# A change to a kernel

A Trainium2 kernel in raw Bass. Each change is traced through the code before it is run; then its result is given, and at the end why.

## The inputs

From the reference program:

~~~python
kernel_name = 'mk_seq_preln_d2_jaxref_r8_4b84d8'
~~~

The reference program's inputs, by name, type and shape:

~~~text
L0_attn_in_features: float32 [16, 256, 128]
L0_attn_Wq: float32 [128, 128]
L0_attn_Wk: float32 [128, 128]
L0_attn_Wv: float32 [128, 128]
L0_attn_Wo: float32 [128, 128]
L0_ffn_router_w: float32 [128, 8]
L0_ffn_router_b: float32 [8]
L0_ffn_w1: float32 [8, 128, 512]
L0_ffn_b1: float32 [8, 512]
L0_ffn_w2: float32 [8, 512, 128]
L0_ffn_b2: float32 [8, 128]
L1_attn_wq: float32 [64, 128]
L1_attn_wk: float32 [64, 128]
L1_attn_wv: float32 [64, 128]
L1_attn_wo: float32 [128, 64]
L1_ffn_w_gate: float32 [128, 8]
L1_ffn_b_gate: float32 [8]
L1_ffn_W1: float32 [8, 128, 512]
L1_ffn_b1: float32 [8, 512]
L1_ffn_W2: float32 [8, 512, 128]
L1_ffn_b2: float32 [8, 128]
~~~

## The kernel

This version passes the check below. Parts that the changes do not touch are left out, as marked.

~~~python
import concourse.bass as bass
from concourse import mybir
from concourse.alu_op_type import AluOpType as ALU
from contextlib import ExitStack
F32 = mybir.dt.float32
BF16 = mybir.dt.bfloat16
I32 = mybir.dt.int32
ACT = mybir.ActivationFunctionType
AX = mybir.AxisListType
P = 128
NSEQ, S, D = 16, 256, 128
TPS = S // P
NT = NSEQ * TPS
H, DH = 16, 8
NQ = H // 4
EPS = 1e-5
NPART = 3
# ... lines 18 to 20 left out
KS = NPART * NPART * DH
KM = KS + NPART
MASKED = -1e30
def counts(value):
    return not isinstance(value, int) or value > 0
def value(eng, v):
    return v if isinstance(v, int) else eng.to_reg(v)
def load_pack(nc, sp, t, dram, w):
    sp.dma_start(t[f"wpack{w}"][:, :, 0:PK], dram[f"wpack{w}"]).then_inc(t["packs_loaded"], 16)
    sp.dma_start(t[f"wpack{w}"][:, :, PK:PK + D], dram[f"b2r{w}"].unsqueeze(0).to_broadcast([P, E, D])).then_inc(t["packs_loaded"], 16)
# ... lines 31 to 34 left out
        stats, mean, rstd, tmp = t["stats"][:, start:NT, :], t["mean"][:, start:NT], t["rstd"][:, start:NT], t["ntmp"][:, :, start:NT]
# ... lines 36 to 60 left out
def causal_attention(nc, t, dram, scratch):
    NU = 12
    NB = 4
    LEAD = 3
    EARLY = LEAD * TPS
    WR, LD = 1, NPART + NPART * NPART
    x, mean, rstd = t["x"], t["mean"], t["rstd"]
    with ExitStack() as ctx:
        def sb(name, shape, dt):
            return ctx.enter_context(nc.sbuf_tensor(name, shape, dt))
        def sem(name):
            return ctx.enter_context(nc.semaphore(name))
        xn = sb("xn", [P, TPS, D], F32)
        xnT = [sb(f"xnT{i}", [D, S], F32) for i in range(NB)]
# ... lines 75 to 80 stand in the diff
        mparts = mpad[:, :, 0:NPART * H].rearrange("p s (a h) -> p s a h", h=H)
        mT = sb("mT", [NPART * H, S], BF16)
        pT = [sb(f"pT{u}", [P, 3 * 512], F32) for u in range(NQ)]
        oT = [sb(f"oT{i}", [P, NQ // 2, S], F32) for i in range(2)]
        rcp = sb("rcp", [P, TPS, H], F32)
        on = sb("on", [P, TPS, D], F32)
        turn = sb("turn", [P, NQ], F32)
        onT = sb("onT", [D, S], F32)
# ... lines 89 to 92 left out
        qst, kst, vaug = t["qst"], t["kst"], t["vaug"]
# ... lines 94 to 98 left out
        xn_ready, xnT_done, xnT_ready = sem("xn_ready"), sem("xnT_done"), sem("xnT_ready")
        qk_done, part1_ready, resid_ready = sem("qk_done"), sem("part1_ready"), sem("resid_ready")
        part2_ready, parts_ready = sem("part2_ready"), sem("parts_ready")
        parts_stored = [sem(f"parts_stored{i}") for i in range(2)]
        stack_loaded = [sem(f"stack_loaded{i}") for i in range(NB)]
        def transfers(c, r, n, k):
            return (c + (n - r)) * (k * 16 // n)
        unit_done, unit_reduced = sem("unit_done"), sem("unit_reduced")
        msplit, mparts_ready = sem("msplit"), sem("mparts_ready")
        mT_done, mT_ready, mrows_loaded = sem("mT_done"), sem("mT_ready"), sem("mrows_loaded")
        v_done, v_ready = sem("v_done"), sem("v_ready")
        scores_done, probs_ready, probs_causal, av_done, oT_ready = sem("scores_done"), sem("probs_ready"), sem("probs_causal"), sem("av_done"), sem("oT_ready")
        o_done, rcp_ready, on_ready = sem("o_done"), sem("rcp_ready"), sem("on_ready")
        onT_done, onT_ready, out_done, x_added = sem("onT_done"), sem("onT_ready"), sem("out_done"), sem("x_added")
# ... lines 113 to 118 stand in the diff
        r_xrT_done, r_xrT_ready, r_both_ready = sem("r_xrT_done"), sem("r_xrT_ready"), sem("r_both_ready")
        r_lg_done, r_lg_read, r_picked, r_ranked = sem("r_lg_done"), sem("r_lg_read"), sem("r_picked"), sem("r_ranked")
        r_rank_read, r_seated, scattered = sem("r_rank_read"), sem("r_seated"), t["scattered"]
# ... lines 122 to 126 left out
        def bank_of(c):
            return 1 - c % 2 if isinstance(c, int) and c < LEAD else 1
        def v_bank(c):
            return 0 if isinstance(c, int) and c == 0 else 1
# ... lines 131 to 136 stand in the diff
                body(b, b % NB, s1=b + LEAD < NSEQ, s2=b + 1 < NSEQ, s4=b > 0)
            tail(NSEQ - 1, (NSEQ - 1) % NB)
        @block.tensor
        def _(pe):
            def transpose_x(c, r, normed):
                pe.wait_ge(xn_ready, c + 1)
                if counts(normed):
                    pe.wait_ge(on_ready, normed * 2)
                if isinstance(c, int) and c == 0:
                    pe.wait_ge(ident_ready, 2)
                before = c - 1 if isinstance(c, int) and c < LEAD else c
                if counts(before):
# ... lines 149 to 152 left out
            def turn_rows(b, g, h, pair):
                first, n = half(g, h)
                i = first + 2 * pair
                if 2 * pair >= n:
                    return
                bank = 1 - pair
                pe.wait_ge(r_xr_ready, i + 2)
                pe.wait_ge(on_ready, 2 * b)
                if bank == 1:
                    pe.wait_ge(resid_ready, min(b + LEAD, NSEQ))
                for k in range(2):
                    last = nc.tensor.transpose(mix_ps[:, bank, S + k * P:S + (k + 1) * P], rxr[:, i + k, 0, 0:D], ident[:])
                last.then_inc(r_xrT_done, 1)
# ... lines 166 to 168 left out
            def logits(b, g, h):
                first, n = half(g, h)
                pe.wait_ge(r_xrT_ready, turned(b))
                pe.wait_ge(consts_loaded, 16 * 10)
                for k in range(n):
                    last = nc.tensor.matmul(mix_ps[:, 0, k * E:(k + 1) * E], rxrT[h][:, k * P:(k + 1) * P], t["wr0"][:],
                                            start=True, stop=True)
                last.then_inc(r_lg_done, 1)
            def rank(g):
# ... lines 178 to 180 left out
                nc.tensor.matmul(out.rearrange("p j e -> p (j e)"), t["before"][:], rpick[:, 0:J + 1, :].rearrange("p j e -> p (j e)"),
                                 start=True, stop=False, skip_group_check=True)
# ... lines 183 to 187 left out
            def project_qk(c, r):
# ... lines 189 to 195 left out
                nc.tensor.matmul(mix_ps[:, bank_of(c), S:2 * S], t["wk0"][:], xnT[r][:], start=True, stop=True).then_inc(qk_done, 1)
# ... lines 197 to 209 left out
            def unit(c, r, k):
                if k == 0:
                    pe.wait_ge(stack_loaded[r], transfers(c, r, NB, LD))
                if k == 1 and counts(c):
                    pe.wait_ge(mT_ready, c)
                if counts(c * NU + k - 1):
# ... lines 216 to 221 left out
                for j in range(n):
                    last = nc.tensor.matmul(bank[:, j, :], qst[r][0:KS, h0 + j, s * P:(s + 1) * P],
                                            kst[r][0:KS, h0 + j, 0:keys], start=False, stop=True, skip_group_check=True)
# ... lines 225 to 229 left out
                    last = nc.tensor.transpose(out[:, s * P:(s + 1) * P], mpad[:, s, :], identb[:])
                last.then_inc(mT_done, 1)
            def scores(c, r, u):
# ... lines 233 to 238 stand in the diff
                    keys = slice(0, P) if bk < 2 else slice(P, S)
                    if bk < 2:
                        for n in range(2):
                            h = head_of(u, 2 * bk + n)
                            last = nc.tensor.matmul(sc_ps[:, bk, n * S:(n + 1) * S], kst[r][0:KM, h, keys],
                                                    qst[r][0:KM, h, :], start=True, stop=True)
                    else:
                        for n in range(4):
                            last = nc.tensor.matmul(sc_ps[:, 2, n * P:(n + 1) * P], kst[r][0:KM, head_of(u, n), keys],
                                                    qst[r][0:KM, head_of(u, n), P:S], start=True, stop=True)
                last.then_inc(scores_done, 1)
            def values(c, r, u):
                if u == 0:
                    pe.wait_ge(v_ready, 2 * (c + 1))
                pe.wait_ge(probs_causal, c * NQ + u + 1)
                if u == 0 and counts(c):
                    pe.wait_ge(oT_ready, c)
                col = (u // 2) * S
                for j in range(4):
                    nc.tensor.matmul(av_ps[32 * j:32 * j + 32, col:col + S], vaug[r % 2][:, 0, head_of(u, j), :], pT[u][:, j * S:(j + 1) * S],
# ... lines 259 to 288 left out
            def prologue():
# ... lines 290 to 296 left out
                pe.wait_ge(mask_ready, 1)
# ... lines 298 to 360 left out
        def _(act):
            def copy_xT(c, r):
                act.wait_ge(xnT_done, c + 1)
                if counts(c - NB + 1):
                    act.wait_ge(v_done, c - NB + 1)
                if counts(c - NB + 1):
                    act.wait_ge(qk_done, c - NB + 1)
                nc.scalar.copy(xnT[r][:], mix_ps[:, bank_of(c), 0:S]).then_inc(xnT_ready, 1)
            def first_part(c, r):
                act.wait_ge(qk_done, c + 1)
                if counts(c - 1):
                    act.wait_ge(parts_stored[r % 2], transfers(c - 2, r % 2, 2, WR))
                nc.scalar.copy(parts[r % 2][:, :, 0, :], mix_ps[:, bank_of(c), :].rearrange("p (w s) -> p w s", w=2)).then_inc(part1_ready, 1)
            def copy_mT(c, r):
                act.wait_ge(mT_done, c + 1)
                if counts(c * 16):
                    act.wait_ge(mrows_loaded, c * 16)
                nc.scalar.copy(mT[:], max_ps[:, 0, :].bitcast(BF16)[0:NPART * H, 0:S]).then_inc(mT_ready, 1)
            def exp(c, u):
                act.wait_ge(scores_done, c * NQ + u + 1)
                if counts((c - 1) * NQ + u + 1):
                    act.wait_ge(av_done, (c - 1) * NQ + u + 1)
                nc.scalar.activation(pT[u][:], sc_ps[:].rearrange("p a s -> p (a s)"), ACT.Exp,
                                     scale=float(DH) ** -0.5).then_inc(probs_ready, 1)
            def take_oT(c, r):
                act.wait_ge(av_done, NQ * (c + 1))
                nc.scalar.copy(oT[r % 2][:].rearrange("p u s -> p (u s)"), av_ps[:]).then_inc(oT_ready, 1)
            def copy_onT(c):
# ... lines 389 to 391 left out
                nc.scalar.copy(onT[:], mix_ps[:, 0, 0:S]).then_inc(onT_ready, 1)
# ... lines 393 to 397 left out
            def take_rows(g, h, pair):
                first, n = half(g, h)
                i = first + 2 * pair
                if 2 * pair >= n:
                    return
                act.wait_ge(r_xrT_done, i // 2 + 1)
                if 2 * g + h >= 2:
                    act.wait_ge(r_lg_done, 2 * g + h - 1)
                nc.scalar.copy(rxrT[h][:, 2 * pair * P:(2 * pair + 2) * P], mix_ps[:, 1 - pair, S:2 * S]).then_inc(r_xrT_ready, 1)
# ... lines 407 to 410 left out
            def take_v(c, r):
                act.wait_ge(v_done, c + 1)
                if counts(NQ * (c - 1)):
                    act.wait_ge(av_done, NQ * (c - 1))
                pairs = vaug[r % 2][:].rearrange("p s (g i) w -> p (s g) i w", i=2)
                for i in range(2):
                    nc.scalar.copy(pairs[:, :, i, (DH + 1) * i:(DH + 1) * i + DH],
                                   mix_ps[:, v_bank(c), 0:S].rearrange("p (g i d) -> p g i d", i=2, d=DH)[:, :, i, :]).then_inc(v_ready, 1)
            def standard_deviations(n, tiles):
                act.wait_ge(var_ready, n)
                nc.scalar.activation(ntmp[:, 4, tiles], ntmp[:, 3, tiles], ACT.Sqrt, bias=t["eps"][:]).then_inc(std_ready, 1)
# ... lines 422 to 433 stand in the diff
                standard_deviations(2, slice(EARLY, NT))
                copy_mT(0, 0)
            def body(b, r, s1=True, s2=True, s4=True):
                g, at = stage(b)
                if s4:
                    take_oT(b - 1, (r - 1) % NB)
# ... lines 440 to 446 left out
                if s1:
                    copy_xT(b + LEAD, (r + LEAD) % NB)
                if at == "B":
                    take_rows(g, 0, 0)
                if at == "C":
                    take_rows(g, 1, 0)
# ... lines 453 to 471 left out
        def _(dve):
# ... lines 473 to 477 left out
            def scales(n, first, end):
# ... lines 479 to 494 left out
            def normalise(c):
                if counts(c):
                    dve.wait_ge(xnT_done, c)
                for s in range(TPS):
                    i = c * TPS + s
                    last = nc.vector.tensor_scalar(xn[:, s, :], x[:, bass.ds(i, 1), :].rearrange("p a d -> p (a d)"),
                                                   mean[:, bass.ds(i, 1)], rstd[:, bass.ds(i, 1)], ALU.subtract, ALU.mult)
                last.then_inc(xn_ready, 1)
            def residual(c, r):
                dve.wait_ge(part1_ready, c + 1)
                if counts(c):
                    dve.wait_ge(parts_ready, c)
# ... lines 507 to 532 left out
            def normalise_o(c):
# ... lines 534 to 537 left out
                nc.vector.reciprocal(rcp[:].rearrange("p s (g i) -> p s g i", i=2), o[:, :, :, :, DH]).then_inc(rcp_ready, 1)
# ... lines 539 to 545 left out
            def add_x(c):
                dve.wait_ge(out_done, c + 1)
                xs = x[:, bass.ds(c * TPS, TPS), :].rearrange("p s d -> p (s d)")
                nc.vector.tensor_tensor(xs, mix_ps[:, 0, S:2 * S], xs, ALU.add).then_inc(x_added, 1)
# ... lines 550 to 554 left out
            def link(ins):
                done[0] += 1
                ins.then_inc(r_step, 1)
                dve.wait_ge(r_step, done[0])
# ... lines 559 to 583 left out
            def take_logits(g, h):
                first, n = half(g, h)
                dve.wait_ge(r_lg_done, 2 * g + h + 1)
                nc.vector.tensor_tensor(rlg[:, 4 * h:4 * h + n, :], mix_ps[:, 0, 0:n * E].rearrange("p (t e) -> p t e", e=E),
                                        t["br0"][:].unsqueeze(1).to_broadcast([P, n, E]), ALU.add).then_inc(r_lg_read, 1)
                dve.wait_ge(r_lg_read, 2 * g + h + 1)
# ... lines 590 to 621 left out
            def seat(g):
                first, n = ROUTED[g]
                J = 2 * n
                link(nc.vector.tensor_tensor(rplace[:, 0:J, :], rplace[:, 0:J, :], rpick[:, 0:J, :], ALU.mult))
                link(nc.vector.reduce_sum(rposf[:, 0:J], rplace[:, 0:J, :], axis=AX.X))
                nc.vector.tensor_copy(rseats[:, :, first:first + n], rposf[:, 0:J].rearrange("p (k t) -> p k t", k=2)).then_inc(r_seated, 1)
                dve.wait_ge(r_seated, g + 1)
            def prologue():
# ... lines 630 to 634 left out
                for va in vaug:
                    for i in range(2):
                        nc.vector.memset(va[:].rearrange("p s (g i) w -> p (s g) i w", i=2)[:, :, i, (DH + 1) * i + DH:(DH + 1) * i + DH + 1], 1.0).then_inc(vaug_ready, 1)
# ... lines 638 to 652 left out
                nc.vector.tensor_copy(t["before"][:], t["tri"][:, 0:P])
# ... lines 654 to 718 left out
        def _(pool):
            def other_parts(c, r):
                pool.wait_ge(part2_ready, c + 1)
                nc.gpsimd.tensor_tensor(parts[r % 2][:, :, 2, :], resid[:], parts[r % 2][:, :, 1, :],
                                        ALU.subtract).then_inc(parts_ready, 1)
            def drop_future(c, u):
                pool.wait_ge(probs_ready, c * NQ + u + 1)
                nc.gpsimd.tensor_tensor(turn[:, u:u + 1], t["eps"][:], t["eps"][:], ALU.add)
                square = pT[u][:, 0:4 * S].rearrange("p (h q) -> p h q", q=S)[:, :, 0:P]
                nc.gpsimd.affine_select(out=square, in_=square, compare_op=ALU.is_ge, fill=0.0, base=0,
                                        pattern=[[0, 4], [1, P]], channel_multiplier=-1)
                square = pT[u][:, 4 * S:4 * S + 4 * P].rearrange("p (h q) -> p h q", q=P)
                nc.gpsimd.affine_select(out=square, in_=square, compare_op=ALU.is_ge, fill=0.0, base=0,
                                        pattern=[[0, 4], [1, P]], channel_multiplier=-1).then_inc(probs_causal, 1)
            def scatter(g, lo, hi):
                first, n = ROUTED[g]
                for m in range(lo, min(hi, 2 * n)):
                    k, i = m // n, first + m % n
                    pool.wait_ge(r_seated, g + 1)
                    pool.wait_ge(r_xr_ready, first + n)
                    if k == 1:
# ... lines 740 to 745 stand in the diff
                pool.wait_ge(blank, 3)
                for name in ("ident", "identb"):
                    nc.gpsimd.affine_select(out=t[name][:], in_=t[name][:], compare_op=ALU.not_equal, fill=1.0,
# ... lines 749 to 767 stand in the diff
                drop_future(b, 1)
                if at == "C" and g:
                    scatter(g - 1, 10, 11)
                drop_future(b, 2)
                if s1:
                    other_parts(b + LEAD, (r + LEAD) % NB)
# ... lines 774 to 784 left out
        def _(sp):
            def store_parts(c, r):
                p = r % 2
                ready, readers = value(sp, c + 1), value(sp, transfers(c - 2, (r - 2) % NB, NB, LD))
                sp.wait_ge(parts_ready, ready)
                if counts(readers):
                    sp.wait_ge(stack_loaded[(r - 2) % NB], readers)
                sp.dma_start(scratch[p].rearrange("w a d h s -> (d h) (w a) s"), parts[p][:].rearrange("p w a s -> p (w a) s")
                             ).then_inc(parts_stored[p], 16)
            def load_rows(c, r):
                ready = value(sp, c + 1)
# ... lines 796 to 818 stand in the diff
                for name in ("wq0", "wk0"):
                    sp.dma_start(t[name][:], dram[name]).then_inc(wqk_loaded, 16)
                sp.dma_start(x[:, EARLY:NT, :], xv[:, EARLY:NT, :]).then_inc(x_rest, 16)
                for name in ("wv0", "wo0"):
                    sp.dma_start(t[name][:], dram[name]).then_inc(wvo_loaded, 16)
                for name in ("wr0", "wr1", "wq1", "wkv1", "wo1", "cst", "tri", "ids"):
                    sp.dma_start(t[name][:], dram[name]).then_inc(consts_loaded, 16)
                for name in ("br0", "br1"):
# ... lines 827 to 835 stand in the diff
                if s1:
                    store_parts(b + LEAD, (r + LEAD) % NB)
                if s2:
                    load_rows(b + 1, (r + 1) % NB)
                if s1:
                    load_stack(b + LEAD, (r + LEAD) % NB, b + 2)
# ... lines 842 to 844 left out
CAP = NT * P
RT = P
NTHR = CAP // RT
REGION = CAP + RT
PK = 2 * FF + FC
NOWHERE = 1 << 20
def n_tiles(slots):
    return 2 * (((slots * NT * P - E) // RT + E + 1) // 2)
# ... lines 853 to 856 left out
    tcmp, tl, ends, past, here, ef, first, row, left, padf = b
# ... lines 858 to 879 left out
    link(nc.vector.scalar_tensor_tensor(out=row[:], in0=ef[:], scalar=float(REGION), in1=row[:], op0=ALU.mult, op1=ALU.add))
# ... lines 881 to 895 left out
def route(nc, t, slots, w, dram, start, GT, NG):
    J = slots * GT
    cuts = (0, (GT + 1) // 2, GT)
    x, mean, rstd, cst = t["x"], t["mean"], t["rstd"], t["cst"]
    rev, region = cst[:, 0:E], cst[:, E + NTHR + n_tiles(2):2 * E + NTHR + n_tiles(2)]
    gates = t["gates"]
    with ExitStack() as ctx:
        def sb(name, shape, dt):
            return ctx.enter_context(nc.sbuf_tensor(f"{name}_{w}", shape, dt))
        def ps(name, shape):
            return ctx.enter_context(nc.psum_tensor(f"{name}_{w}", shape, F32))
        def sem(name):
            return ctx.enter_context(nc.semaphore(name))
# ... lines 909 to 921 left out
        scattered, counted = t["scattered"], sem("counted")
        xr_ready, both_ready, xT_done, xT_ready = sem("xr_ready"), sem("both_ready"), sem("xT_done"), sem("xT_ready")
        lg_done, lg_read, picked, ranked, rank_read = sem("lg_done"), sem("lg_read"), sem("picked"), sem("ranked"), sem("rank_read")
        seated, gate_in, gate_exp, step = sem("seated"), sem("gate_in"), sem("gate_exp"), sem("step")
# ... lines 926 to 934 left out
        def _(dve):
            done = [0]
            def link(ins):
                done[0] += 1
                ins.then_inc(step, 1)
                dve.wait_ge(step, done[0])
            def normalise(g):
                par = g
                for k in range(GT):
                    i = start + g * GT + k
                    nc.vector.tensor_scalar(xr[par][:, k, 0, 0:D], x[:, i, :], mean[:, i:i + 1], rstd[:, i:i + 1],
                                            ALU.subtract, ALU.mult).then_inc(xr_ready, 1)
# ... lines 947 to 952 left out
            def choose(g):
# ... lines 954 to 967 left out
            def seat(g):
                ts = slice(start + g * GT, start + (g + 1) * GT)
                dve.wait_ge(ranked, g + 1)
                link(nc.vector.tensor_tensor(place[:], rank_ps[:, 0:J, :], filled[:].unsqueeze(1).to_broadcast([P, J, E]), ALU.add))
                link(nc.vector.tensor_tensor(place[:], place[:], pick[:, 0:J, :], ALU.mult))
                nc.vector.tensor_tensor(filled[:], rank_ps[:, J, :], filled[:], ALU.add).then_inc(rank_read, 1)
                link(nc.vector.reduce_sum(posf[:], place[:], axis=AX.X))
                nc.vector.tensor_copy(seats[:, :, ts], posf[:].rearrange("p (k t) -> p k t", k=slots)).then_inc(seated, 1)
                dve.wait_ge(seated, g + 1)
                dve.wait_ge(rank_read, g + 1)
# ... lines 978 to 1001 left out
        def _(act):
            for g in range(NG):
                for h in range(2):
                    n, rows = 2 * g + h, (cuts[h + 1] - cuts[h]) * P
# ... lines 1006 to 1008 left out
                    nc.scalar.copy(xrT[h][:, 0:rows], xT_ps[h][:, 0:rows]).then_inc(xT_ready, 1)
# ... lines 1010 to 1018 left out
        def _(pe):
            def logits(g):
# ... lines 1021 to 1036 left out
            def rank(g):
# ... lines 1038 to 1041 left out
                nc.tensor.matmul(rank_ps[:].rearrange("p j e -> p (j e)"), t["before"][:], pick[:].rearrange("p j e -> p (j e)"),
                                 start=True, stop=False, skip_group_check=True)
# ... lines 1044 to 1067 left out
def experts(nc, t, slots, w, ys):
    NI, pads, tidx, queue = n_tiles(slots) // 2, t["pads"], t["tidx"], t["queue"]
    ident, wpack = t["ident"], t[f"wpack{w}"]
    with ExitStack() as ctx:
        def sb(name, shape, n=2, dt=F32):
            return [ctx.enter_context(nc.sbuf_tensor(f"{name}{i}_{w}", shape, dt)) for i in range(n)]
        def ps(name, shape):
            return ctx.enter_context(nc.psum_tensor(f"{name}_{w}", shape, F32))
        def sem(name):
            return ctx.enter_context(nc.semaphore(name))
# ... lines 1078 to 1083 left out
        xt_loaded = [sem(f"xt_loaded{i}") for i in range(4)]
        y_stored = t[f"y_stored{w}"]
        xT_done, xT_ready, w_ready = sem("xT_done"), sem("xT_ready"), sem("w_ready")
        go_ready = sem("go_ready")
        h_done, hT_ready, y_done, y_ready = sem("h_done"), sem("hT_ready"), sem("y_done"), sem("y_ready")
# ... lines 1089 to 1118 left out
        def _(sp):
            def load(i, r):
                rows = [sp.value_load(tidx[0:1, 1, bass.ds(i * 2 + s, 1)], min_val=0, max_val=E * REGION - RT) for s in range(2)]
# ... lines 1122 to 1125 left out
                for s in range(2):
                    sp.dma_start(xt[r][:, s, :], queue[bass.ds(rows[s], RT), :]).then_inc(xt_loaded[r], 16)
            sp.wait_ge(t["scattered"], 16 * NT * (2 + w))
# ... lines 1129 to 1238 left out
def combine(nc, t, ys, out):
    x, gates = t["x"], t["gates"]
    NCH = 8
# ... lines 1242 to 1244 left out
    with ExitStack() as ctx:
        back = ctx.enter_context(nc.sbuf_tensor("last_back", [P, NT, D], F32))
        loaded = t["loaded"]
        added, stored = ctx.enter_context(nc.semaphore("last_added")), ctx.enter_context(nc.semaphore("stored"))
        block = ctx.enter_context(nc.Block())
        @block.sync
        def _(sp):
            wait_results(sp, t, 1, 1)
            for c in range(NCH):
                sp.dma_start(back[:, c * CT:(c + 1) * CT, :], ys_v[0, c]).then_inc(loaded[c], 16)
            for c in range(NCH):
                sp.wait_ge(added, (c + 1) * CT)
                sp.dma_start(out_v[c], x[:, c * CT:(c + 1) * CT, :]).then_inc(stored, 16)
            sp.wait_ge(stored, 16 * NCH)
        @block.vector
        def _(dve):
            for i in range(NT):
                if i % CT == 0:
                    dve.wait_ge(loaded[i // CT], 48)
# ... lines 1264 to 1275 stand in the diff
    ys_v = ys.rearrange("(k c t p) d -> k c p t d", k=2, c=NCH, p=P)
    o = E + NTHR + n_tiles(2)
    region = cst[:, o:o + E]
    with ExitStack() as ctx:
        def sb(name, shape, dt=F32):
            return ctx.enter_context(nc.sbuf_tensor(f"{name}_1", shape, dt))
        def ps(name):
            return ctx.enter_context(nc.psum_tensor(f"{name}_1", [P, 512], F32))
        def sem(name):
            return ctx.enter_context(nc.semaphore(f"{name}_1"))
        back = sb("back", [P, 2, NT, D])
        AT, B = sb("AT", [D, D]), sb("B", [D, D])
        xn = [sb(f"xn{i}", [P, TPS, D]) for i in range(2)]
        xnT = [sb(f"xnT{i}", [D, S]) for i in range(2)]
        g_sb, t1, m_sb = [sb(f"g{i}", [D, D]) for i in range(2)], [sb(f"t1{i}", [D, D]) for i in range(2)], [sb(f"m{i}", [D, D]) for i in range(2)]
        shift = sb("shift", [P, NT])
        xrT = [sb(f"xrT{i}", [D, 512]) for i in range(2)]
        lg, gexp, gsum = sb("lg", [P, NT, E]), sb("gexp", [P, NT, E]), sb("gsum", [P, NT])
# ... lines 1294 to 1297 left out
        weighed, added, combined, step = sem("weighed"), sem("added"), sem("combined"), sem("step")
        var_ready, std_ready, shift_ready = sem("var_ready"), sem("std_ready"), sem("shift_ready")
        ab_done, ab_ready = sem("ab_done"), sem("ab_ready")
        xn_ready, g_done, xg_ready, t1_done, t1_ready = sem("xn_ready"), sem("g_done"), sem("xg_ready"), sem("t1_done"), sem("t1_ready")
        m_done, m_ready, o_done, x_added = sem("m_done"), sem("m_ready"), sem("o_done"), sem("x_added")
        xr_ready, xrT_done, xrT_ready, lg_done, lg_read = sem("xr_ready"), sem("xrT_done"), sem("xrT_ready"), sem("lg_done"), sem("lg_read")
        picked, ranked, seated = sem("picked"), sem("ranked"), sem("seated")
        counted, gate_in, gate_exp = sem("counted"), sem("gate_in"), sem("gate_exp")
        block = ctx.enter_context(nc.Block())
# ... lines 1307 to 1318 stand in the diff
        @block.sync
        def _(sp):
            wait_results(sp, t, 2, 0)
            for c in range(NCH):
# ... lines 1323 to 1327 left out
        def _(pool):
# ... lines 1329 to 1332 left out
            def scatter(j):
                g = [n for n, (first, k) in enumerate(LATER) if first <= j < first + k][0]
                pool.wait_ge(seated, g + 1)
                pool.wait_ge(xr_ready, j + 1)
                scatter_rows(nc, t, scattered, 0, j)
            for c in range(AHEAD):
                add(c)
            sent = 0
# ... lines 1341 to 1347 stand in the diff
                scatter(j)
        @block.scalar
        def _(act):
            def weigh(c):
                for j in range(TPS * c, TPS * c + TPS):
                    if j % CT == 0:
                        act.wait_ge(loaded[j // CT], 32)
                    nc.scalar.mul(back[:, 0, j, :], back[:, 0, j, :], gates[:, 0, j:j + 1]).then_inc(weighed, 1)
            def deviations(n, first, k):
                act.wait_ge(var_ready, n + 1)
                nc.scalar.activation(ntmp[:, 4, first:first + k], ntmp[:, 3, first:first + k], ACT.Sqrt, bias=t["eps"][:]).then_inc(std_ready, 1)
            def take_xg(i):
                act.wait_ge(g_done, i + 1)
                if i >= 2:
                    act.wait_ge(o_done, i - 1)
                nc.scalar.copy(xnT[i % 2][:], x_ps[:, 0:S])
                nc.scalar.copy(g_sb[i % 2][:], g_ps[:, 0:D]).then_inc(xg_ready, 1)
            def take_m(i):
                act.wait_ge(m_done, i + 1)
                if i >= 2:
                    act.wait_ge(o_done, i - 1)
                nc.scalar.copy(m_sb[i % 2][:], m_ps[:, 0:D]).then_inc(m_ready, 1)
# ... lines 1370 to 1374 left out
            def route_rows(h):
                g, first, n = halves[h]
# ... lines 1377 to 1379 left out
            def take_rows(h):
                g, first, n = halves[h]
                act.wait_ge(xrT_done, h + 1)
                if h >= 2:
                    act.wait_ge(lg_done, h - 1)
                nc.scalar.copy(xrT[h % 2][:, 0:n * P], xr_ps[:, 0:n * P]).then_inc(xrT_ready, 1)
            act.wait_ge(ab_done, 1)
            nc.scalar.copy(AT[:], t1_ps[:, 0:D])
            nc.scalar.mul(B[:], m_ps[:, 0:D], (3.0 / DL) ** 0.5).then_inc(ab_ready, 1)
# ... lines 1389 to 1411 stand in the diff
                    route_rows(h)
            act.wait_ge(gate_in, 1)
            nc.scalar.activation(gexp[:], gexp[:], ACT.Exp).then_inc(gate_exp, 1)
        @block.tensor
        def _(pe):
# ... lines 1417 to 1443 left out
            def turn_rows(h):
                g, first, n = halves[h]
                pe.wait_ge(xr_ready, first + n)
                if h:
                    pe.wait_ge(xrT_ready, h)
                for k in range(n):
                    last = nc.tensor.transpose(xr_ps[:, k * P:(k + 1) * P], rxr[:, first + k, 0, 0:D], ident[:])
                last.then_inc(xrT_done, 1)
            def logits(h):
                g, first, n = halves[h]
                pe.wait_ge(xrT_ready, h + 1)
                if h:
                    pe.wait_ge(lg_read, h)
                for k in range(n):
                    last = nc.tensor.matmul(lg_ps[:, k * E:(k + 1) * E], xrT[h % 2][:, k * P:(k + 1) * P], t["wr1"][:], start=True, stop=True)
                last.then_inc(lg_done, 1)
            def rank(g):
                J = LATER[g][1]
                pe.wait_ge(picked, g + 1)
                out = rank_ps[:, 0:(J + 1) * E].rearrange("p (j e) -> p j e", e=E)
                nc.tensor.matmul(out.rearrange("p j e -> p (j e)"), t["before"][:], pick[:, 0:J + 1, :].rearrange("p j e -> p (j e)"),
                                 start=True, stop=False, skip_group_check=True)
                for j in range(J):
                    last = nc.tensor.matmul(out[:, j + 1:J + 1, :], t["onesb"][:], pick[:, j:j + 1, :].to_broadcast([P, J - j, E]),
                                            start=False, stop=(j == J - 1), skip_group_check=True)
                last.then_inc(ranked, 1)
            nc.tensor.matmul(t1_ps[:, 0:D], t["wkv1"][:, 0:D], t["wq1"][:], start=True, stop=True)
            nc.tensor.matmul(m_ps[:, 0:D], t["wkv1"][:, D:2 * D], t["wo1"][:], start=True, stop=True).then_inc(ab_done, 1)
# ... lines 1472 to 1489 stand in the diff
            def link(ins):
                done[0] += 1
                ins.then_inc(step, 1)
                dve.wait_ge(step, done[0])
            def over_e(a):
                return a.unsqueeze(2).to_broadcast([P, a.shape[1], E])
            def combine_rows(c):
                for j in range(TPS * c, TPS * c + TPS):
                    dve.wait_ge(added, j + 1)
                    nc.vector.scalar_tensor_tensor(out=x[:, j, :], in0=back[:, 1, j, :], scalar=gates[:, 1, j:j + 1],
                                                   in1=x[:, j, :], op0=ALU.mult, op1=ALU.add).then_inc(combined, 1)
                for j in range(TPS * c, TPS * c + TPS):
                    dve.wait_ge(combined, j + 1)
                    last = nc.vector.bn_stats(stats[:, j, :], x[:, j, :])
                return last
            def scales(first, n):
                ts = slice(first, first + n)
# ... lines 1507 to 1515 left out
            def inverse(n, first, k):
                dve.wait_ge(std_ready, n + 1)
                link(nc.vector.reciprocal(rstd[:, first:first + k], ntmp[:, 4, first:first + k]))
            def normalise(i):
                if i >= 2:
                    dve.wait_ge(g_done, i - 1)
                for s in range(TPS):
                    j = i * TPS + s
                    last = nc.vector.tensor_scalar(xn[i % 2][:, s, :], x[:, j, :], mean[:, j:j + 1], rstd[:, j:j + 1], ALU.subtract, ALU.mult)
                last.then_inc(xn_ready, 1)
            def add_x(i):
                dve.wait_ge(o_done, i + 1)
                xs = x[:, i * TPS:(i + 1) * TPS, :].rearrange("p s d -> p (s d)")
                nc.vector.tensor_tensor(xs, o_ps[:, 0:S], xs, ALU.add).then_inc(x_added, 1)
# ... lines 1530 to 1533 left out
            def shifts(g):
                first, n = LATER[g]
                ts = slice(first, first + n)
                nc.vector.scalar_tensor_tensor(out=shift[:, ts], in0=mean[:, ts], scalar=-1.0, in1=rstd[:, ts],
                                               op0=ALU.mult, op1=ALU.mult).then_inc(shift_ready, 1)
            def take_logits(h):
                g, first, n = halves[h]
                dve.wait_ge(lg_done, h + 1)
                nc.vector.tensor_tensor(lg[:, first:first + n, :], lg_ps[:, 0:n * E].rearrange("p (t e) -> p t e", e=E),
                                        t["br1"][:].unsqueeze(1).to_broadcast([P, n, E]), ALU.add).then_inc(lg_read, 1)
                dve.wait_ge(lg_read, h + 1)
            def choose(g):
# ... lines 1546 to 1553 left out
                if g and n < LATER[g - 1][1]:
# ... lines 1555 to 1557 left out
            def seat(g):
                first, n = LATER[g]
                ranks = rank_ps[:, 0:(n + 1) * E].rearrange("p (j e) -> p j e", e=E)
                dve.wait_ge(ranked, g + 1)
                link(nc.vector.tensor_tensor(place[:, 0:n, :], ranks[:, 0:n, :], filled[:].unsqueeze(1).to_broadcast([P, n, E]), ALU.add))
                nc.vector.tensor_tensor(filled[:], ranks[:, n, :], filled[:], ALU.add)
                link(nc.vector.tensor_tensor(place[:, 0:n, :], place[:, 0:n, :], pick[:, 0:n, :], ALU.mult))
                link(nc.vector.reduce_sum(posf[:, 0:n], place[:, 0:n, :], axis=AX.X))
                nc.vector.tensor_copy(rseats[:, 0, first:first + n], posf[:, 0:n]).then_inc(seated, 1)
                dve.wait_ge(seated, g + 1)
            nc.vector.memset(pick[:], 0.0)
            link(nc.vector.tensor_copy(filled[:], region))
            combine_rows(0)
            link(combine_rows(1))
# ... lines 1572 to 1610 stand in the diff
            link(nc.vector.reduce_sum(gsum[:], gexp[:], axis=AX.X))
            nc.vector.reciprocal(gates[:, 0, :], gsum[:])
def program(nc, dram):
    ys = nc.dram_tensor("expert_rows", (2 * NT * P, D), F32).ap()
    scratch = [nc.dram_tensor(f"parts_scratch{i}", (2, NPART, DH, H, S), BF16).ap() for i in range(2)]
    with ExitStack() as ctx:
# ... lines 1617 to 1627 left out
        alloc(ctx, ("x", [P, NT, D], F32), ("stats", [P, NT, 6], F32), ("mean", [P, NT], F32), ("rstd", [P, NT], F32),
              ("ntmp", [P, 5, NT], F32), ("eps", [P, 1], F32), ("ident", [P, P], F32), ("identb", [P, P], BF16),
# ... lines 1630 to 1634 left out
        with ExitStack() as c1:
            alloc(c1, ("wq0", [D, D], F32), ("wk0", [D, D], F32), ("wv0", [D, D], F32), ("wo0", [D, D], F32),
                  ("mask_qk", [P, 4, P], BF16))
            t["qst"] = [c1.enter_context(nc.sbuf_tensor(f"qst{i}", [P, H, S], BF16)) for i in range(4)]
            t["kst"] = [c1.enter_context(nc.sbuf_tensor(f"kst{i}", [P, H, S], BF16)) for i in range(4)]
            t["vaug"] = [c1.enter_context(nc.sbuf_tensor(f"vaug{i}", [P, TPS, H, 32], F32)) for i in range(2)]
# ... lines 1641 to 1687 left out
~~~

## The check

Each version is built for the chip and then run in the instruction-level simulator with its race detector on. The run must end, and the outputs must be finite and agree with the reference within bounds. A version can fail by a data race, a semaphore race, a deadlock, NaN or inf, wrong values, a read of memory that it has not written, or a refusal by the build. The simulator fills memory that was never written with NaN and refuses most reads of bytes that still belong to an earlier tile.

## Change 1, to the kernel above

~~~diff
--- before.py
+++ after.py
@@ -75,6 +75,7 @@
         parts = [sb(f"parts{i}", [P, 2, NPART, S], BF16) for i in range(2)]
         idle = sb("idle", [P, 1], F32)
         resid = sb("resid", [P, 2, S], F32)
+        ones_row = sb("ones_row", [NPART, P], BF16)
         mx = sb("mx", [P, TPS, H], F32)
         mres = sb("mres", [P, TPS, H], F32)
         mpad = sb("mpad", [P, TPS, P], BF16)
@@ -113,6 +114,7 @@
         stats_done = sem("stats_done")
         x_early, x_rest, wqk_loaded, wvo_loaded, consts_loaded = sem("x_early"), sem("x_rest"), sem("wqk_loaded"), sem("wvo_loaded"), sem("consts_loaded")
         blank, ident_ready, mask_ready, ones_ready, vaug_ready, eps_ready = sem("blank"), sem("ident_ready"), sem("mask_ready"), sem("ones_ready"), sem("vaug_ready"), sem("eps_ready")
+        ones_loaded = sem("ones_loaded")
         scaling, var_ready, std_ready = sem("scaling"), sem("var_ready"), sem("std_ready")
         stats, ntmp = t["stats"], t["ntmp"]
         r_step, r_var_ready, r_std_ready, r_xr_ready = sem("r_step"), sem("r_var_ready"), sem("r_std_ready"), sem("r_xr_ready")
@@ -131,6 +133,22 @@
         def unit_heads(k):
             return (0, 4 * k, 4) if k < 4 else (1, 2 * (k - 4), 2)
         block = ctx.enter_context(nc.Block())
+        def stack_free(eng, c, r, shifted):
+            stored, read = transfers(c, r % 2, 2, WR), NQ * (c - 3)
+            eng.wait_ge(parts_stored[r % 2], stored)
+            if counts(shifted):
+                eng.wait_ge(mrows_loaded, shifted * 16)
+            if counts(read):
+                eng.wait_ge(scores_done, read)
+        def load_keys(eng, c, r):
+            for i in range(NPART):
+                rows = slice(NPART * i * DH, NPART * (i + 1) * DH)
+                eng.dma_start(kst[r][rows, :, :], scratch[r % 2][1].rearrange("a d h s -> (a d) (h s)")).then_inc(stack_loaded[r], 16)
+        def load_queries(eng, c, r):
+            for i in range(NPART):
+                for a in range(NPART):
+                    rows = slice((NPART * i + a) * DH, (NPART * i + a + 1) * DH)
+                    eng.dma_start(qst[r][rows, :, :], scratch[r % 2][0, i].rearrange("d h s -> d (h s)")).then_inc(stack_loaded[r], 16)
         def run(eng, body, prologue, tail):
             prologue()
             for b in range(NSEQ):
@@ -233,6 +251,8 @@
                 if u == 0:
                     pe.wait_ge(stack_loaded[r], transfers(c, r, NB, LD))
                     pe.wait_ge(mrows_loaded, (c + 1) * 16)
+                    if c == 0:
+                        pe.wait_ge(ones_loaded, 16 * NB)
                 if counts(c * NQ + u):
                     pe.wait_ge(probs_ready, c * NQ + u)
                 for bk in range(3):
@@ -422,12 +442,18 @@
             def prologue():
                 act.wait_ge(eps_ready, 1)
                 nc.scalar.activation(idle[:], t["eps"][:], ACT.Sqrt)
+                act.wait_ge(ones_ready, 1)
+                for c in range(NB):
+                    act.dma_start(kst[c][KS:KM, :, :].rearrange("a h s -> a (h s)").rearrange("a (n k) -> a n k", k=P),
+                                  ones_row[:].unsqueeze(1).to_broadcast([NPART, H * S // P, P])).then_inc(ones_loaded, 16)
                 standard_deviations(1, slice(0, EARLY))
                 copy_xT(0, 0)
                 copy_xT(1, 1)
                 first_part(0, 0)
                 first_part(1, 1)
                 copy_xT(2, 2)
+                stack_free(act, 0, 0, 0)
+                load_queries(act, 0, 0)
                 act.wait_ge(vaug_ready, 6)
                 take_v(0, 0)
                 first_part(2, 2)
@@ -740,6 +766,7 @@
                         pool.wait_ge(r_both_ready, 2 * g + 2)
                     scatter_rows(nc, t, scattered, k, i)
             def prologue():
+                nc.gpsimd.memset(ones_row[:], 1.0).then_inc(ones_ready, 1)
                 nc.gpsimd.memset(ident[:], 0.0).then_inc(blank, 1)
                 nc.gpsimd.memset(identb[:], 0.0).then_inc(blank, 1)
                 nc.gpsimd.memset(t["mask_qk"][:], 0.0).then_inc(blank, 1)
@@ -749,19 +776,8 @@
                                             base=0, pattern=[[-1, P]], channel_multiplier=1).then_inc(ident_ready, 1)
                 nc.gpsimd.affine_select(out=t["mask_qk"][:], in_=t["mask_qk"][:], compare_op=ALU.is_ge, fill=MASKED,
                                         base=0, pattern=[[0, 4], [-1, P]], channel_multiplier=1).then_inc(mask_ready, 1)
-                pool.wait_ge(mask_ready, 1)
-                for c in range(2):
-                    nc.gpsimd.memset(kst[c][64:96, :, :], 1.0).then_inc(ones_ready, 1)
-                pool.wait_ge(ones_ready, 2)
-                other_parts(0, 0)
-                other_parts(1, 1)
-                pool.wait_ge(parts_ready, 2)
-                nc.gpsimd.memset(kst[2][64:96, :, :], 1.0).then_inc(ones_ready, 1)
-                pool.wait_ge(ones_ready, 3)
-                other_parts(2, 2)
-                pool.wait_ge(parts_ready, 3)
-                nc.gpsimd.memset(kst[3][64:96, :, :], 1.0).then_inc(ones_ready, 1)
-                pool.wait_ge(ones_ready, 4)
+                for c in range(LEAD):
+                    other_parts(c, c)
             def body(b, r, s1=True, s2=True, s4=True):
                 g, at = stage(b)
                 drop_future(b, 0)
@@ -796,23 +812,9 @@
                 sp.wait_ge(mT_ready, ready)
                 sp.dma_start(qst[r][KS:KM, :, :], mT[:]).then_inc(mrows_loaded, 16)
             def load_stack(c, r, shifted=0):
-                p = r % 2
-                stored, read = value(sp, transfers(c, p, 2, WR)), value(sp, NQ * (c - 3))
-                rows = value(sp, shifted * 16)
-                sp.wait_ge(parts_stored[p], stored)
-                if isinstance(c, int) and c < NB:
-                    sp.wait_ge(ones_ready, c + 1)
-                if counts(rows):
-                    sp.wait_ge(mrows_loaded, rows)
-                if counts(read):
-                    sp.wait_ge(scores_done, read)
-                for i in range(NPART):
-                    rows = slice(NPART * i * DH, NPART * (i + 1) * DH)
-                    sp.dma_start(kst[r][rows, :, :], scratch[p][1].rearrange("a d h s -> (a d) (h s)")).then_inc(stack_loaded[r], 16)
-                for i in range(NPART):
-                    for a in range(NPART):
-                        rows = slice((NPART * i + a) * DH, (NPART * i + a + 1) * DH)
-                        sp.dma_start(qst[r][rows, :, :], scratch[p][0, i].rearrange("d h s -> d (h s)")).then_inc(stack_loaded[r], 16)
+                stack_free(sp, c, r, shifted)
+                load_keys(sp, c, r)
+                load_queries(sp, c, r)
             def prologue():
                 xv = dram["x"].rearrange("(t p) d -> p t d", p=P)
                 sp.dma_start(x[:, 0:EARLY, :], xv[:, 0:EARLY, :]).then_inc(x_early, 16)
@@ -827,9 +829,10 @@
                     sp.dma_start(t[name][:], dram[name].to_broadcast([P, E])).then_inc(consts_loaded, 16)
                 store_parts(0, 0)
                 store_parts(1, 1)
-                load_stack(0, 0)
+                stack_free(sp, 0, 0, 0)
+                load_keys(sp, 0, 0)
+                load_stack(1, 1)
                 store_parts(2, 2)
-                load_stack(1, 1)
                 load_rows(0, 0)
                 load_stack(2, 2)
             def body(b, r, s1=True, s2=True, s4=True):
@@ -1264,12 +1267,12 @@
                 nc.vector.scalar_tensor_tensor(out=x[:, i, :], in0=back[:, i, :], scalar=gates[:, 0, i:i + 1],
                                                in1=x[:, i, :], op0=ALU.mult, op1=ALU.add).then_inc(added, 1)
 DL = 64
-SCALED = ((0, 2), (2, 2), (4, 4), (8, 4), (12, 4))
+SCALED = ((0, 2), (2, 4), (6, 4), (10, 3), (13, 3))
 LATER = ((0, 8), (8, 8), (16, 4), (20, 4), (24, 4), (28, 4))
 def bridge(nc, t, dram, ys):
-    NCH, AHEAD = 8, 4
+    NCH, AHEAD = 8, 6
     CT = NT // NCH
-    LAST = 5
+    LAST = 4
     x, mean, rstd, stats, ntmp, ident = t["x"], t["mean"], t["rstd"], t["stats"], t["ntmp"], t["ident"]
     gates, top, filled, cst = t["gates"], t["top"], t["filled"], t["cst"]
     rxr, rseats, scattered, loaded = t["rxr"], t["rseats"], t["scattered"], t["loaded"]
@@ -1307,12 +1310,10 @@
         closes = {n + k - 1 - AHEAD: i for i, (n, k) in enumerate(SCALED) if n + k > AHEAD}
         routed = {(first + n) // TPS: i for i, (first, n) in enumerate(LATER)}
         halves = [(g, first + h, 4) for g, (first, n) in enumerate(LATER) for h in range(0, n, 4)]
-        def turns(i):
-            return [h for h, (g, first, n) in enumerate(halves) if sum(LATER[g]) // TPS + 2 + (first - LATER[g][0]) // 4 == i]
         def rows_at(i):
-            return turns(i + 1)
+            return [h for h, (g, first, n) in enumerate(halves) if sum(LATER[g]) // TPS + 1 + (first - LATER[g][0]) // 4 == i]
         def choices(i):
-            return [g for g, (first, n) in enumerate(LATER) if (first + n) // TPS + 2 + n // 4 == i]
+            return [g for g, (first, n) in enumerate(LATER) if (first + n) // TPS + 1 + n // 4 == i]
         def roots(i):
             return 2 + sum(c < i for c in closes) + sum(a < i for a in routed)
         SLOTS = NSEQ + 1 + LAST
@@ -1341,7 +1342,7 @@
             for i in range(SLOTS):
                 if i + AHEAD < NSEQ:
                     add(i + AHEAD)
-                while sent < NT and sent < 2 * (i - 8):
+                while sent < NT and sent < 2 * (i - 7) and i + AHEAD < NSEQ:
                     scatter(sent)
                     sent += 1
             for j in range(sent, NT):
@@ -1389,23 +1390,23 @@
             weigh(0)
             weigh(1)
             deviations(0, 0, 4)
-            weigh(2)
-            weigh(3)
-            deviations(1, 4, 4)
+            for c in range(2, AHEAD + 1):
+                weigh(c)
+            deviations(1, 4, 8)
             for i in range(SLOTS):
+                for h in rows_at(i - 1):
+                    take_rows(h)
+                if i < NSEQ:
+                    take_xg(i)
+                if 0 <= i - 1 < NSEQ:
+                    take_m(i - 1)
                 if i - 1 in closes:
                     n, k = SCALED[closes[i - 1]]
                     deviations(roots(i - 1), TPS * n, TPS * k)
                 if i - 1 in routed:
                     deviations(roots(i - 1), *LATER[routed[i - 1]])
-                if i + AHEAD < NSEQ:
-                    weigh(i + AHEAD)
-                if i < NSEQ:
-                    take_xg(i)
-                if 0 <= i - 1 < NSEQ:
-                    take_m(i - 1)
-                for h in turns(i):
-                    take_rows(h)
+                if i + AHEAD + 1 < NSEQ:
+                    weigh(i + AHEAD + 1)
                 if i < NSEQ:
                     take_t1(i)
                 for h in rows_at(i):
@@ -1472,18 +1473,18 @@
             for i in range(SLOTS):
                 if i < NSEQ:
                     turn(i)
+                for h in rows_at(i - 1):
+                    logits(h)
+                for g in choices(i - 1):
+                    rank(g)
                 if 0 <= i - 1 < NSEQ:
                     second_product(i - 1)
-                for h in turns(i):
-                    turn_rows(h)
                 if i < NSEQ:
                     first_product(i)
-                for h in turns(i):
-                    logits(h)
                 if 0 <= i - 1 < NSEQ:
                     outputs(i - 1)
-                for g in choices(i):
-                    rank(g)
+                for h in rows_at(i):
+                    turn_rows(h)
         @block.vector
         def _(dve):
             done = [0]
@@ -1572,39 +1573,41 @@
             scales(0, 4)
             combine_rows(2)
             inverse(0, 0, 4)
-            link(combine_rows(3))
-            scales(4, 4)
+            normalise(0)
+            for c in range(3, AHEAD):
+                last = combine_rows(c)
+            link(last)
+            scales(4, 8)
             for i in range(SLOTS):
                 if i == 1:
-                    inverse(1, 4, 4)
-                if i - 1 in closes:
-                    n, k = SCALED[closes[i - 1]]
-                    inverse(roots(i - 1), TPS * n, TPS * k)
-                if i < NSEQ:
-                    normalise(i)
-                if i - 1 in routed:
-                    inverse(roots(i - 1), *LATER[routed[i - 1]])
-                    shifts(routed[i - 1])
-                for g in choices(i - 1):
-                    seat(g)
-                for h in turns(i - 1):
-                    take_logits(h)
-                for g in choices(i):
-                    choose(g)
+                    inverse(1, 4, 8)
+                if i + 1 < NSEQ:
+                    normalise(i + 1)
                 if i + AHEAD < NSEQ:
                     last = combine_rows(i + AHEAD)
                     if i in closes:
                         link(last)
-                        n, k = SCALED[closes[i]]
-                        scales(TPS * n, TPS * k)
+                for h in rows_at(i - 1):
+                    take_logits(h)
+                for g in choices(i - 1):
+                    seat(g)
+                if i - 1 in closes:
+                    n, k = SCALED[closes[i - 1]]
+                    inverse(roots(i - 1), TPS * n, TPS * k)
+                if i - 1 in routed:
+                    inverse(roots(i - 1), *LATER[routed[i - 1]])
+                    shifts(routed[i - 1])
+                if i in closes:
+                    n, k = SCALED[closes[i]]
+                    scales(TPS * n, TPS * k)
                 if 0 <= i - 1 < NSEQ:
                     last = add_x(i - 1)
                     if i in routed:
                         link(last)
                         dve.wait_ge(xn_ready, i)
                         scales(*LATER[routed[i]])
-            for g in choices(SLOTS - 1):
-                seat(g)
+                for g in choices(i):
+                    choose(g)
             nc.vector.tensor_tensor(gexp[:], lg[:], over_e(top[:, 0, :]), ALU.subtract).then_inc(gate_in, 1)
             tables(nc, dve, t, 1, bufs, link, counted)
             dve.wait_ge(gate_exp, 1)
~~~

### Trace

**Step 1. The hunks in order.**
- New `ones_row` `[3, 128]` BF16 in SBUF (256 bytes per partition); new semaphore `ones_loaded`.
- `stack_free`, `load_keys` and `load_queries` replace the body of `load_stack`; they touch `kst`, `qst`, `scratch`, `parts_stored`, `mrows_loaded`, `scores_done`, `stack_loaded`.
- PE `scores(0, ·, 0)` also waits `ones_loaded` for `16 * NB`.
- ACT prologue: four DMAs of ones into `kst[c][KS:KM]`, then `load_queries(act, 0, 0)`.
- Pool prologue: memset of `ones_row`; the memsets of `kst[·][64:96]` and their waits go; `other_parts(0..2)` run in a row.
- SP: `load_keys(0)` only, `load_stack(1)` before `store_parts(2, 2)`.
- Bridge: `SCALED`, `AHEAD` 6, `LAST` 4, `rows_at`, `choices`, the scatter bound, and the slot order on ACT, PE and DVE.

**Step 2. The ones rows.** KS = 3·3·8 = 72 and KM = 75. `load_keys` writes rows 0:24, 24:48 and 48:72; the ACT DMA writes 72:75. The old memset of 64:96 overlapped the load, hence its `ones_ready` wait in `load_stack`; the ranges are now disjoint, so dropping it loses nothing. Does anything read rows 75:96? The printed readers use `0:KS` and `0:KM`. Destination `[3, 32, 128]` equals the broadcast source `[NPART, H * S // P, P]`, bf16 to bf16, and partition comes from dim 0. A repeated source is allowed by the Trainium skill's DMA page; only a repeated destination is not. The source is written by the Pool memset, then `act.wait_ge(ones_ready, 1)`, whose only increment is that memset. Four DMAs give 64 = `16 * NB`, a full sum, and PE waits for it at c = 0, before all later `scores`.

**Step 3. Two issuers for stack 0.** SP's keys are 3 DMAs, ACT's queries 9: 12·16 = 192. `transfers(0, 0, 4, 12)` = 4·48 = 192, so the PE wait needs both. ACT waits `parts_stored[0]` ≥ `transfers(0,0,2,1)` = 16.
Can `store_parts(2, 2)` overwrite `scratch[0]` while ACT's queries still read it, now that SP no longer issues them? It waits `stack_loaded[0]` ≥ `transfers(0, 0, NB, LD)` = 192, which includes ACT's nine. That also keeps the second increment of `parts_stored[0]` behind ACT's wait at 16, so that wait can be met by one store alone. `load_stack(4)` comes still later on SP, so its increments of `stack_loaded[0]` cannot fill the count of 192.

**Step 4. Prologue cycle.** ACT now blocks on store 0. That store needs `parts_ready` 1, from `other_parts(0)`, from `part2_ready`, from `residual(0)`, from `first_part(0, 0)`, which ACT issues earlier. SP has no printed wait on a later ACT step before it: loads come first. `store_parts(2, 2)` needs `parts_ready` 3, hence `first_part(2, 2)`, which follows ACT's queries; these need only store 0. DVE's and PE's prologue bodies are left out; no printed line makes `residual(0)` wait for `take_v`.

**Step 5. Pool waits removed.** Gone are `mask_ready` 1, `ones_ready` 2..4, `parts_ready` 2 and 3. PE has its own `pe.wait_ge(mask_ready, 1)`. Does `other_parts(2)` write `parts[0]` under store 0? `first_part(2)` waits `parts_stored[0]` 16 before `part1_ready` 3, which leads to `part2_ready` 3. `resid` reuse is held by DVE's `dve.wait_ge(parts_ready, c)`.

**Step 6. Bridge tables.** `closes` = {3:2, 6:3, 9:4}; `routed` = {4:0, 8:1, 10:2, 12:3, 14:4, 16:5}; they are disjoint. `rows_at` gives h0..h7 at 5, 6, 9, 10, 11, 13, 15, 17. `choices` gives g0..g5 at 7, 11, 12, 14, 16, 18. SLOTS = 21, so the last `seat` is at slot 19, and removing the trailing `seat` drops nothing. `roots`: 3→2, 4→3, 6→4, 8→5, 9→6, 10→7, matching the order of `scales` after the first two.

**Step 7. Statistics before use.** `normalise(i + 1)` runs at slot i. Sequence 2 at slot 1 follows `inverse(1, 4, 8)`, which covers sequences 2–5. Sequence 6 is normalised at slot 5; its inverse is at slot 4, after `combine_rows(9)` at slot 3. Sequence 10: slot 9, inverse slot 7. Sequence 13: slot 12, inverse slot 10. `normalise(0)` follows the linked `inverse(0, 0, 4)`. The buffer `xn[(i+1)%2]` is held by `g_done` ≥ i. At routed slot i, `xn_ready` ≥ i covers sequences below i, exactly those whose `mean` is rewritten.

**Step 8. Weighing and adds.** ACT weighs 0..6, then i+7 at slot i, ending 15 at i = 8. Pool adds 0..5, then i+6. `scales(4, 8)` needs add(5), so weigh(5), which precedes `deviations(1, 4, 8)`. Could an early scatter starve an add? At i = 8 Pool issues add(14), then scatter 0 and 1, waiting for `seat(0)` at DVE slot 8; that slot needs only added tiles up to 29. add(15) follows and DVE needs it at slot 9. No ring forms.

**Step 9. Slot cycle in general.** In slot i, PE `turn(i)` needs `normalise(i)` of DVE slot i−1; `logits` needs ACT `take_rows`, first in ACT's slot, which needs `turn_rows` of PE slot i−1. `rank` needs `choose` of slot i−1. `take_xg(i)` follows `turn(i)`; `take_m(i-1)` follows `second_product(i-1)`, placed before `first_product`. DVE `inverse` needs ACT's deviations after those, and they need `var_ready` from slot i−1. `route_rows` at slot 5 needs `shifts(0)` of DVE slot 5; PE's `turn_rows` stands last in its slot and waits `xr_ready`. At slot 17 nothing differs. The slot graph is acyclic on the printed waits.

**Step 10. Reuse in routing.** `choose(2)` at the end of slot 12 could overwrite `pick` used by group 1; `seat(1)` runs earlier in slot 12 and waits `ranked` 2, so both readers are done. `rank(2)` waits `picked` 3, issued after `seat(1)` closed on `seated`. `xr_ps` is held by `xrT_ready`, `lg_ps` by `lg_read`, `xrT[h % 2]` by `lg_done` ≥ h−1. `choose(0)` at slot 7 follows `take_logits` of h0 at 6 and h1 at 7.

**Step 11. Weighing.** No fault was found. The riskiest new access is ACT's read of `scratch[0]` beside SP's `store_parts(2, 2)`; the wait on `stack_loaded[0]` for 192 closes it. What remains open is in unprinted prologue and product bodies. The forecast is a pass.

Verdict before the run: it passes the check (chance of passing: 85 in 100).

### Result

The version passed the check.

## Why change 1 passed

A near version failed with a data race:

~~~text
RaceCondition: Single-core race (core 0)
READ(rstd) without proper synchronization with prior op WRITE(rstd) which is DVE instruction #962, but this READ is only synchronized with DVE instructions through #961.
Prior Instruction I-8834 : DVE Reciprocal wait:S[std_ready_1]>=6 out=[dt.float32@rstd_set+8:[[32, 128], [1, 8]]] in=[dt.float32@ntmp_set+136:[[160, 128], [1, 8]]]  update:S[step_1]++1
[cut]
~~~

From that version to this one:

~~~diff
--- before.py
+++ after.py
@@ -1586,4 +1586,6 @@
                 if i + AHEAD < NSEQ:
                     last = combine_rows(i + AHEAD)
+                    if i in closes:
+                        link(last)
                 for h in rows_at(i - 1):
                     take_logits(h)
@@ -1597,5 +1599,4 @@
                     shifts(routed[i - 1])
                 if i in closes:
-                    link(last)
                     n, k = SCALED[closes[i]]
                     scales(TPS * n, TPS * k)
~~~

The place where it could most easily have broken is slot 9 of the bridge's DVE loop. `9` is in `closes`, and `i - 1` = 8 is in `routed`. `link` attaches its increment of `step` to the instruction it is given, but raises `done` when it is called.

In the near version `link(last)` came after `inverse(roots(8), 8, 8)` and `shifts(1)`. The last `bn_stats` of `combine_rows(15)`, earlier in the queue, already raised `step` uncounted. With N counted before, the reciprocal's link waited for N+1, which `bn_stats` alone could meet.

The message fits: roots(8) is 5, hence `std_ready` ≥ 6, and output `rstd` at offset 8, 8 wide. Nothing stands between that `bn_stats` and the reciprocal in slot 9, so #961 is likely the `bn_stats`. The reader is not named; likely it is `shifts(1)`.

Here `if i in closes: link(last)` follows `combine_rows` at once, so counts follow issue order and the reciprocal's wait needs its own increment. Slots 3 and 6 have no link between the two places.

The deciding rule, that each count must be met only by the increment it names, comes from the code. The VectorE page adds that the DRAIN does not make a same-engine read after write safe.

On a chip. No chip run of this version is shown, and a pass in the simulator leaves that open.

The trace in hindsight. The forecast was right, but no step tested the place of `link(last)`, the nearest danger; steps 6 and 7 placed slots and inverses correctly without asking which increment meets each `step` wait. Step 7 says `xn_ready` ≥ i covers "exactly those whose `mean` is rewritten"; at i = 8 it covers sequences 0 to 7, while `LATER[1]` rewrites tiles 8 to 15, sequences 4 to 7. The wait is still sufficient. The recounted tables, `roots`, the semaphore count of 192 from 12 DMAs and the 21 slots hold. Steps 4 and 9 rest partly on left-out prologue and product bodies; the simulator pass settles those doubts for the simulated run only.

To carry over. When a reordering moves a helper that attaches an increment to an earlier instruction but counts it at the call, check that no other counted increment of the same semaphore is issued between the two. Run the slots where two such tables meet, as `closes` and `routed` do at slot 9.
